# A change to a kernel

A Trainium2 kernel in raw Bass. Each change is traced through the code before it is run; then its result is given, and at the end why.

## The inputs

The reference program's inputs, by name, type and shape:

~~~text
x: float32 [4, 256, 256]
ctx_512: float32 [4, 256, 64]
L0_attn_Wv: float32 [256, 256]
L0_attn_Wg: float32 [256, 256]
L0_attn_bg: float32 [256]
L0_attn_Wq: float32 [256, 256]
L0_attn_bq: float32 [256]
L0_attn_Wo: float32 [256, 256]
L0_xattn_W_k: float32 [64, 64]
L0_xattn_b_k: float32 [64]
L0_xattn_ln_gamma: float32 [256]
L0_xattn_ln_beta: float32 [256]
L0_ffn_router_w: float32 [256, 8]
L0_ffn_gate_w: float32 [8, 256, 256]
L0_ffn_up_w: float32 [8, 256, 256]
L0_ffn_down_w: float32 [8, 256, 256]
L0_ffn_shared_gate_w: float32 [256, 256]
L0_ffn_shared_up_w: float32 [256, 256]
L0_ffn_shared_down_w: float32 [256, 256]
~~~

## The kernel

This version passes the check below. Parts that the changes do not touch are left out, as marked.

~~~python
from contextlib import ExitStack
import concourse.bass as bass
from concourse import mybir
from concourse.alu_op_type import AluOpType as ALU
ACT = mybir.ActivationFunctionType
AX = mybir.AxisListType
F32 = mybir.dt.float32
F32R = mybir.dt.float32r
BF16 = mybir.dt.bfloat16
U32 = mybir.dt.uint32
I32 = mybir.dt.int32
P = 128
LN_EPS = 1e-5
SIM_EPS = 1e-6
DECAY = 0.95
PE_ORDER = """
# ... lines 17 to 40 stand in the diff
    turned1_lo:1 memory:0 centre_kv:0 centre_kv:1 residual2:0 turned1_lo:2 memory:1 sim_stats:0
    turned1_lo:3 residual2:1 sim_scale:0 memory:2 residual3:0 sim_stats:1 residual2:2 sim_scale:1
    memory:3 turned3_lo:0 sim_stats:2 residual3:1 residual2:3 route:0 sim_scale:2 shared_hidden:0
    turned3_lo:1 sim_stats:3 residual3:2 route:1 sim_scale:3 destination:0 destination:1 residual3:3
    turned3_lo:2 shared_hidden:1 route:2 shared_add:0 turned3_lo:3 destination:2 route:3
    destination:3 shared_hidden:2 shared_add:1 slot_table:3 shared_hidden:3 shared_add:2
# ... lines 47 to 59 stand in the diff
        name, _, n = item.partition(":")
        yield name, int(n)
def decoder_kernel(nc, x, ctx_in, Wv, Wg, bg, Wq, bq, Wo, W_k, b_k, gamma, beta,
                   router_w, gate_w, up_w, down_w, sh_gate_w, sh_up_w, sh_down_w, out):
    B, S, D = x.shape
    C = ctx_in.shape[2]
    E = router_w.shape[1]
    KT = D // P
    TB = S // P
    NT = B * TB
    N = B * S
    NS = (N + E * (P - 1)) // P
# ... lines 72 to 80 left out
    TILE_RING = 2 * KT
# ... lines 82 to 86 left out
    with ExitStack() as ctx:
        def sb(name, shape, dt=F32):
            return ctx.enter_context(nc.sbuf_tensor(name, shape, dt))
        def bank(name):
            return ctx.enter_context(nc.psum_tensor(name, [P, 512], F32))
        def sem(name):
            return ctx.enter_context(nc.semaphore(name))
# ... lines 94 to 100 stand in the diff
        xT3_hi = sb("xT3_hi", [P, 2, KT, S], F32R)
        xT3_lo = sb("xT3_lo", [P, 2, KT, S], F32R)
# ... lines 103 to 110 stand in the diff
        dn_hi = sb("dn_hi", [P, E, KT, D], F32R)
        dn_lo = sb("dn_lo", [P, E, KT, D], F32R)
        kvT_all = sb("kvT_all", [C, B, S])
        kv_rows = sb("kv_rows", [P, B, KT, C])
# ... lines 115 to 121 left out
        ez = sb("ez", [P, TB, S])
        hs = xn1
# ... lines 124 to 132 left out
        ident = sb("ident", [P, P])
        below = sb("below", [P, P], BF16)
        ones = sb("ones", [P, P], BF16)
        expo = sb("expo", [P, TB])
# ... lines 137 to 143 stand in the diff
        io_s = sb("io_s", [1, NS])
        bn = sb("bn", [P, 4, B, TB, 6])
        mv = sb("mv", [P, 4, B, TB, 2])
        vareps = sb("vareps", [P, 4, B, TB])
        rstd = sb("rstd", [P, 4, B, TB])
        shift = sb("shift", [P, 4, B, TB])
        eps_row = sb("eps_row", [P, B, TB])
        nmax = sb("nmax", [P, B, TB])
        ssum = sb("ssum", [P, B, TB])
        rsum = sb("rsum", [P, B, TB])
# ... lines 154 to 159 stand in the diff
        dest_f = sb("dest_f", [P, NT])
        dest = sb("dest", [P, NT], U32)
# ... lines 162 to 171 left out
        xg = xs
        xgT_hi, xgT_lo = xT1_hi[:, :, :, 0:P], xT1_lo[:, :, :, 0:P]
        hT_hi, hT_lo = xT1_hi[:, :, :, P:2 * P], xT1_lo[:, :, :, P:2 * P]
        rh = tg
        ry = tq[:, :, :, :].rearrange("p b k s -> p (b k) s")
        bT, bU, bG, bQ, bV, bO, bS, bM = [bank(n) for n in ("bT", "bU", "bG", "bQ", "bV", "bO", "bS", "bM")]
# ... lines 178 to 184 stand in the diff
        ps_kv = bS[:, :].rearrange("p (b k c) -> p b k c", b=B, c=C)
        spare = 2 * TB * E
        def ps_row(n):
            nonlocal spare
            spare += n
            return bT[0:1, spare - n:spare]
        ntile, tile_s, te_f, offset = ps_row(E), ps_row(NS), ps_row(NS), ps_row(NS)
        psX, psH, psGU, psY = [psT, psS], [psU, psM], [bG, bQ], [psV, psO]
        x_in = [sem(f"x_in{b}") for b in range(B)]
        small_in = {n: sem(f"{n}_in") for n in ("wk", "ctx", "bk", "bias", "wo", "gamma", "beta", "rw", "shd")}
        stage_in = [sem(f"stage_in{r}") for r in range(RING)]
        unit_hi, proj_lo, unit_lo = sem("unit_hi"), sem("proj_lo"), sem("unit_lo")
        ident_raw, ident_made, below_raw, consts_made = sem("ident_raw"), sem("ident_made"), sem("below_raw"), sem("consts_made")
        dve_consts, rows_raw, rows_ready, pad_made = sem("dve_consts"), sem("rows_raw"), sem("rows_ready"), sem("pad_made")
        half_bias, rw_split = sem("half_bias"), sem("rw_split")
        KINDS = LN1, LN2, SIM, LN3 = range(4)
        bn_raw, stats, eps_added, rstd_made, negated, shift_made = ([sem(f"{n}{kind}") for kind in KINDS] for n in
                                                           ("bn_raw", "stats", "eps_added", "rstd_made", "negated", "shift_made"))
# ... lines 203 to 213 stand in the diff
                                               for n in ("ctx_t", "ctxT_made", "kv_done", "kvT_made"))
        kv_rows_done, kv_rows_made = sem("kv_rows_done"), sem("kv_rows_made")
        kv_mean_made, kv_centred, eps_row_made = sem("kv_mean_made"), [sem(f"kv_centred{h}") for h in range(2)], sem("eps_row_made")
# ... lines 217 to 223 stand in the diff
        down_done, y_made = sem("down_done"), sem("y_made")
        added = [sem(f"added{r}") for r in range(TILE_RING)]
# ... lines 226 to 232 stand in the diff
                      (rows(down_w[e]), dn_hi[:, e], dn_lo[:, e])]
        SHARED_LO = 2
# ... lines 235 to 240 left out
        def pad_regions(queue, engine, first, last):
# ... lines 242 to 244 left out
            for e in range(first, last):
                queue.dma_start(x_sorted[bass.ds(count[e - first] + e * REGION, P), :], pad[:, :]).then_inc(padded, 16)
        block = ctx.enter_context(nc.Block())
        @block.sync
        def _(sp):
            def load_x(b):
                sp.dma_start(res[:, b * TB:(b + 1) * TB, :], x[b].rearrange("(t p) d -> p t d", p=P)).then_inc(x_in[b], 16)
# ... lines 252 to 260 left out
            def load(name, dst, src, scattered_words=False):
                sp.dma_start(dst, src, allow_slow_non_contiguous=scattered_words).then_inc(small_in[name], 16)
# ... lines 263 to 278 left out
            sp.wait_ge(pad_made, 1)
            sp.dma_start(x_sorted[E * REGION:E * REGION + P, :], pad[:, :]).then_inc(padded, 16)
            for n in range(PROJ, len(units)):
                load_unit(n)
# ... lines 283 to 289 stand in the diff
            pad_regions(sp, mybir.EngineType.SP, 0, E // 2)
            def first_rows(s, n):
                _, values = nc.values_load_multi_w_load_instructions(
                    tr[0:1, bass.ds(s, n)], engines=[mybir.EngineType.SP], min_val=0, max_val=E * REGION,
                    skip_runtime_bounds_check_because="slot_table's rows start a tile of a region or the padding behind them")
                return values
            def load_rows(r, row):
                sp.dma_start(xg[:, r, :], x_sorted[bass.ds(row, P), :]).then_inc(xg_in[r], 16)
            sp.wait_ge(table_made, 1)
# ... lines 299 to 304 stand in the diff
                store_base(b)
            with sp.Fori(0, NS // TILE_RING - 1) as i:
                row = first_rows(i * TILE_RING + TILE_RING, TILE_RING)
                for q in range(TILE_RING):
                    sp.wait_ge(tx_done, i * TILE_RING + (q + 1))
                    sp.wait_ge(tid_made, i * TILE_RING + (q + 1))
                    load_rows(q, row[q])
            row = first_rows(NS - NS % TILE_RING, NS % TILE_RING)
            for q in range(NS % TILE_RING):
                sp.wait_ge(tx_done, NS - NS % TILE_RING - TILE_RING + q + 1)
                sp.wait_ge(tid_made, NS - NS % TILE_RING - TILE_RING + q + 1)
                load_rows(q, row[q])
        @block.gpsimd
        def _(pool):
            g = nc.gpsimd
            g.memset(ident[:, :], 0.0).then_inc(ident_raw, 1)
            g.memset(expo[:, :], -0.5).then_inc(ident_raw, 1)
# ... lines 322 to 335 left out
            def sim_eps(b):
                pool.wait_ge(stats[LN2], b + 1)
                g.tensor_scalar(eps_row[:, b, :], mv[:, LN2, b, :, 1], SIM_EPS / SIM_SCALE ** 2, LN_EPS * SIM_EPS / SIM_SCALE ** 2,
                                ALU.mult, ALU.add).then_inc(eps_row_made, 1)
            def rsqrt(kind, b):
                pool.wait_ge(stats[kind], b + 1)
                if kind == SIM:
                    pool.wait_ge(eps_row_made, b + 1)
                    g.tensor_tensor(vareps[:, kind, b, :], mv[:, kind, b, :, 1], eps_row[:, b, :], ALU.add).then_inc(eps_added[kind], 1)
                else:
                    g.tensor_scalar(vareps[:, kind, b, :], mv[:, kind, b, :, 1], LN_EPS, None, ALU.add).then_inc(eps_added[kind], 1)
                if kind != SIM and (kind, b) != (LN1, 0):
                    g.tensor_scalar(shift[:, kind, b, :], mv[:, kind, b, :, 0], -1.0, None, ALU.mult).then_inc(negated[kind], 1)
                pool.wait_ge(eps_added[kind], b + 1)
                g.tensor_tensor(rstd[:, kind, b, :], vareps[:, kind, b, :], expo[:, :], ALU.pow).then_inc(rstd_made[kind], 1)
                if kind != SIM and (kind, b) != (LN1, 0):
                    pool.wait_ge(negated[kind], b + 1 if kind != LN1 else b)
# ... lines 353 to 372 stand in the diff
            def weight_lo(n):
                pool.wait_ge(unit_hi, n + 1)
                g.tensor_tensor(units[n][2], stage[:, n % RING], f32(units[n][1]), ALU.subtract).then_inc(unit_lo, 1)
# ... lines 376 to 383 stand in the diff
                pool.wait_ge(tid_made, s + 1)
                pool.wait_ge(y_made, s + 1)
                g.indirect_dma_start(out_rows, bass.IndirectOffsetOnAxis(tid[:, s:s + 1], 0), ry[:, s % TILE_RING, :], None,
                                     bounds_check=N - 1, oob_is_err=False, compute_op=ALU.add).then_inc(added[s % TILE_RING], 16)
            pool.wait_ge(base_out, 16 * B)
            for s in range(NS):
                add_rows(s)
            for r in range(TILE_RING):
                pool.wait_ge(added[r], 16 * ((NS - r + TILE_RING - 1) // TILE_RING))
        @block.scalar
        def _(act):
            a = nc.scalar
            def normalise(kind, b, dst, made):
                act.wait_ge(shift_made[kind], b + 1 if kind != LN1 else b)
                for i in range(TB):
                    last = a.activation(dst[:, i, :], res[:, b * TB + i, :], ACT.Identity, bias=shift[:, kind, b, i:i + 1],
                                        scale=rstd[:, kind, b, i:i + 1])
                last.then_inc(sm[made], 1)
            def norm1(b):
                if b == 1:
                    act.wait_ge(sm["xn1_made"], 1)
# ... lines 405 to 415 stand in the diff
            def turned_wk(_):
                act.wait_ge(wk_t, 1)
                a.copy(wkT[:, :], bM[0:C, 0:C]).then_inc(wkT_made, 1)
            def turned_ctx(h):
                act.wait_ge(ctx_t[h], 1)
                if h == 0:
                    act.wait_ge(rows_ready, 1)
                a.copy(xs[0:C, 2 * h:2 * h + 2, 0:S], (psO, psS)[h][0:C]).then_inc(ctxT_made[h], 1)
            def kv_bias(h):
                act.wait_ge(kv_done[h], 1)
                act.wait_ge(small_in["bk"], 16)
                for i in range(2):
                    last = a.activation(kvT(2 * h + i), (psU, psM)[h][0:C, i, :], ACT.Identity, bias=bk[:, :],
                                        accum_out=kv_sum[:, 2 * h + i:2 * h + i + 1])
                last.then_inc(kvT_made[h], 1)
            def turned_kv(_):
                act.wait_ge(kv_rows_done, 1)
                a.copy(kv_rows[:, :, :, :], ps_kv).then_inc(kv_rows_made, 1)
            def mixed(b):
# ... lines 435 to 438 left out
            def turned1_hi(b):
# ... lines 440 to 449 left out
            def gate_tanh(b):
# ... lines 451 to 456 left out
            def query_tanh(b):
# ... lines 458 to 462 left out
                last.then_inc(sm["tq_made"], 1)
            def turned2(b):
# ... lines 465 to 467 left out
                a.copy(xT2[:, b % 2], psU).then_inc(sm["xT2_made"], 1)
            def softmax_exp(b):
                act.wait_ge(sm["z_made"], b + 1)
                if b >= 1:
                    act.wait_ge(sm["x3_made"], b * TB)
                for i in range(TB):
                    last = a.activation(ez[:, i, :], z[:, i, :], ACT.Exp, bias=nmax[:, b, i:i + 1],
                                        scale=-1.0, accum_out=ssum[:, b, i:i + 1])
                last.then_inc(sm["exp_made"], 1)
# ... lines 477 to 504 stand in the diff
                    halve_biases()
                    halved = True
                if (name, n) == ("shared_tanh", B - 1):
# ... lines 508 to 511 left out
            def rows_hi(s, r, reused):
# ... lines 513 to 515 left out
                a.copy(xgT_hi[:, r], psX[r][:, :, 0:P]).then_inc(xg_hi_made, 1)
            def tile_tanh(s, r, reused):
# ... lines 518 to 524 stand in the diff
                    act.wait_ge(down_done, s - 1)
                a.copy(hT_hi[:, r], psH[r][:, :, 0:P]).then_inc(hT_hi_made, 1)
            def result(s, r, q, n):
# ... lines 528 to 534 stand in the diff
            rows_hi(2, 0, True)
            for s in range(NS + 1):
                if s + 1 < NS:
# ... lines 538 to 547 left out
        def _(dve):
# ... lines 549 to 555 left out
            def statistics(kind, b, tile, updated=None):
                for i in range(TB):
                    if updated:
                        dve.wait_ge(sm[updated], b * TB + i + 1)
                    v.bn_stats(bn[:, kind, b, i, :], tile(i)).then_inc(bn_raw[kind], 1)
                for i in range(TB):
                    dve.wait_ge(bn_raw[kind], b * TB + i + 1)
                    last = v.bn_aggr(mv[:, kind, b, i, :], bn[:, kind, b, i, :])
                last.then_inc(stats[kind], 1)
# ... lines 565 to 567 left out
            def norm1(b):
# ... lines 569 to 573 left out
            def weight_lo(n):
# ... lines 575 to 578 left out
                v.tensor_tensor(xT1_lo[:, b % 2], psT, f32(xT1_hi[:, b % 2]), ALU.subtract).then_inc(sm["xT1_lo_made"], 1)
            def turned3_lo(b):
                dve.wait_ge(sm["xT3_hi_made"], b + 1)
                v.tensor_tensor(xT3_lo[:, b % 2], psM, f32(xT3_hi[:, b % 2]), ALU.subtract).then_inc(sm["xT3_lo_made"], 1)
# ... lines 583 to 600 left out
                    v.scalar_tensor_tensor(res[:, t, :], psO[:, i, :], MEM_SCALE, res[:, t, :], ALU.mult, ALU.add).then_inc(sm["x2_made"], 1)
# ... lines 602 to 612 left out
            def sim_scale(b):
# ... lines 614 to 616 left out
                dve.wait_ge(rstd_made[SIM], b + 1)
# ... lines 618 to 622 left out
                if b >= 1:
                    dve.wait_ge(sm["exp_made"], b)
                for i in range(TB):
                    last = v.tensor_tensor_reduce(z[:, i, :], psS[:, i, :], bet[:, :], -1.0, LARGE, ALU.add, ALU.min,
                                                  nmax[:, b, i:i + 1])
                last.then_inc(sm["z_made"], 1)
            def residual3(b):
# ... lines 630 to 640 stand in the diff
                v.tensor_reduce(mx[:, b, :], ps_lg, AX.X, ALU.max).then_inc(sm["mx_made"], 1)
                dve.wait_ge(sm["mx_made"], n)
# ... lines 643 to 645 left out
                last.then_inc(sm["cand_made"], 1)
                dve.wait_ge(sm["cand_made"], n)
                v.tensor_reduce(idx[:, :], ps_lg, AX.X, ALU.min).then_inc(sm["idx_made"], 1)
                dve.wait_ge(sm["idx_made"], n)
                v.tensor_tensor(onehot[:, b * TB:(b + 1) * TB, :], ps_lg, idx[:, :].unsqueeze(2).to_broadcast([P, TB, E]),
                                ALU.is_equal).then_inc(sm["onehot_made"], 1)
            def destination(b):
                n = b + 1
                tiles = slice(b * TB, (b + 1) * TB)
# ... lines 655 to 657 left out
                v.tensor_tensor(ps_rank, ps_rank, io_reg[:, :, :], ALU.add).then_inc(sm["row_made"], 1)
                dve.wait_ge(sm["row_made"], n)
                v.tensor_tensor(row_e[:, :, :], ps_rank, onehot[:, tiles, :], ALU.mult).then_inc(sm["row_picked"], 1)
# ... lines 661 to 663 left out
                v.tensor_copy(dest[:, tiles], dest_f[:, tiles]).then_inc(sm["dest_made"], 1)
            def slot_table(_):
                step = [0]
                dve.wait_ge(sm["rank_done"], B)
# ... lines 668 to 678 left out
                link(v.tensor_tensor(cmp_s[:, :, :], cmp_s[:, :, :], ntile.unsqueeze(1).to_broadcast([1, NS, E]), ALU.mult))
                link(v.tensor_reduce(preceding[:, :], cmp_s[:, :, :], AX.X, ALU.add))
                link(v.tensor_tensor(offset, tile_s, preceding[:, :], ALU.subtract))
                link(v.tensor_scalar(tr_f[:, :], offset, float(P), None, ALU.mult))
# ... lines 683 to 698 stand in the diff
                dve.wait_ge(rw_split, 1)
                v.tensor_tensor(rw_lo[:, :, :], rw[:, :, :], f32(rw_hi[:, :, :]), ALU.subtract).then_inc(rw_split, 1)
            steps = {"stats1": stats1, "norm1": norm1, "weight_lo": weight_lo, "turned1_lo": turned1_lo,
# ... lines 702 to 705 left out
            for name, n in steps_of(DVE_ORDER):
                steps[name](n)
                if (name, n) == ("memory", 0):
                    split_router()
            def hidden(s, r):
# ... lines 711 to 720 stand in the diff
                v.tensor_tensor(hT_lo[:, r], psH[r][:, :, 0:P], f32(hT_hi[:, r]), ALU.subtract).then_inc(hT_lo_made, 1)
            rows_lo(0, 0, 0)
# ... lines 723 to 744 left out
        def _(pe):
            T = nc.tensor
            def product(out_ap, pairs):
                terms = [(a, c) for a, _, c, _ in pairs] + [(b, c) for _, b, c, _ in pairs] + [(a, d) for a, _, _, d in pairs]
                for i, (l, r) in enumerate(terms):
                    last = T.matmul(out_ap, l, r, start=(i == 0), stop=(i == len(terms) - 1))
                return last
            def turn(ps, rows_of, done):
                for i in range(TB):
                    for k in range(KT):
                        last = T.transpose(ps[:, k, i * P:(i + 1) * P], rows_of[:, i, k * P:(k + 1) * P], ident[:, :])
                last.then_inc(sm[done], 1)
            def turn1(b):
# ... lines 758 to 760 left out
                if b >= 1:
                    pe.wait_ge(sm["xT1_lo_made"], b)
                turn(psT, xn1[:, b % 2], "t1_done")
            def turn2(b):
                pe.wait_ge(sm["x2_made"], (b + 1) * TB)
                if b == 0:
                    pe.wait_ge(kvT_made[0], 1)
                else:
# ... lines 769 to 780 stand in the diff
                pe.wait_ge(sm["xT1_lo_made"], b + 1)
                if b >= 1:
                    pe.wait_ge(sm[read], b)
# ... lines 784 to 786 left out
                last.then_inc(sm[done], 1)
            def turn_wk(_):
                pe.wait_ge(small_in["wk"], 16)
                pe.wait_ge(ident_made, 1)
                T.transpose(bM[0:C, 0:C], wk_nat[:, :], ident[0:C, 0:C]).then_inc(wk_t, 1)
# ... lines 792 to 811 left out
            def recall(b):
# ... lines 813 to 823 left out
            def context_mix(b):
# ... lines 825 to 829 left out
            def similarity(b):
# ... lines 831 to 833 left out
                else:
                    pe.wait_ge(sm["z_made"], b)
                for i in range(TB):
                    last = T.matmul(psS[:, i, :], mixT[:, b % 2, i * P:(i + 1) * P], kvT(b), start=True, stop=True)
                last.then_inc(sm["sim_done"], 1)
            def router(b):
# ... lines 840 to 851 stand in the diff
                pe.wait_ge(dve_consts, 2)
                pe.wait_ge(sm["onehot_made"], b + 1)
                if b == 0:
                    pe.wait_ge(sm["xT1_lo_made"], B)
# ... lines 856 to 861 left out
                for i in range(1, TB):
                    for t in range(first, first + i):
                        last = T.matmul(ps_rank[:, i, :], ones[:, :], onehot[:, t, :], start=False, stop=True)
                if b == B - 1:
# ... lines 866 to 888 stand in the diff
                                        start=(k == 0), stop=(k == KT - 1))
                last.then_inc(sm["sd_done"], 1)
            steps = {"turn1": turn1, "turn2": turn2, "turn3": turn3, "turn_wk": turn_wk, "turn_ctx": turn_ctx,
                     "kv": kv, "turn_kv": turn_kv, "context_mix": context_mix, "recall": recall, "similarity": similarity,
# ... lines 893 to 901 stand in the diff
            def rows_turn(s, r, q, loads, reused):
                pe.wait_ge(xg_in[q], loads * 16)
# ... lines 904 to 913 left out
            def gate_up(s, r, e, reused):
                pe.wait_ge(xg_lo_made, s + 1)
                if reused:
                    pe.wait_ge(rh_made, s - 1)
                product(psGU[r][:, :], [(xgT_hi[:, r, k, :], xgT_lo[:, r, k, :], gu_hi[:, e, k, :], gu_lo[:, e, k, :])
                                        for k in range(KT)]).then_inc(gu_done, 1)
            def hidden_turn(s, r, reused):
                pe.wait_ge(rh_made, s + 1)
# ... lines 922 to 926 left out
            def down(s, r, e, reused):
                pe.wait_ge(hT_lo_made, s + 1)
                if reused:
                    pe.wait_ge(y_made, s - 1)
                product(psY[r][:, 0, :], [(hT_hi[:, r, k, :], hT_lo[:, r, k, :], dn_hi[:, e, k, :], dn_lo[:, e, k, :])
                                          for k in range(KT)]).then_inc(down_done, 1)
            pe.wait_ge(table_made, 1)
            e = experts(0, NS)
# ... lines 935 to 945 stand in the diff
                if s < NS:
                    hidden_turn(s, s % 2, s >= 2)
                if s >= 1 and s != NS - 1:
# ... lines 949 to 973 left out
~~~

## The check

Each version is built for the chip and then run in the instruction-level simulator with its race detector on. The run must end, and the outputs must be finite and agree with the reference within bounds. A version can fail by a data race, a semaphore race, a deadlock, NaN or inf, wrong values, a read of memory that it has not written, or a refusal by the build. The simulator fills memory that was never written with NaN and refuses most reads of bytes that still belong to an earlier tile.

## Change 1, to the kernel above

~~~diff
--- before.py
+++ after.py
@@ -17,24 +17,24 @@
     turn1:0 turn_wk:0 turn_ctx:0 turn_ctx:1 gate:0 query:0 value:0 turn1:1 kv:0 kv:1 query:1 gate:1
     recall:0 turn1:2 turn_kv:0 turn2:0 value:1 context_mix:0 gate:2 similarity:0 turn1:3 recall:1
     query:2 turn2:1 value:2 context_mix:1 gate:3 similarity:1 recall:2 query:3 turn2:2 value:3
-    context_mix:2 turn3:0 similarity:2 recall:3 router:0 shared_up:0 turn2:3 router_turn:0
-    shared_gate:0 context_mix:3 turn3:1 similarity:3 router:1 rank:0 shared_gate:1 router_turn:1
-    shared_down:0 rank:1 shared_up:1 turn3:2 router:2 router_turn:2 shared_gate:2 turn3:3 rank:2
-    shared_up:2 router:3 router_turn:3 rank:3 shared_down:1 shared_gate:3 shared_up:3 shared_down:2
-    shared_down:3
+    context_mix:2 turn3:0 similarity:2 recall:3 router:0 turn2:3 shared_gu:0 context_mix:3 turn3:1
+    similarity:3 router:1 rank:0 shared_turn:0 shared_down:0 rank:1 shared_gu:1 turn3:2 router:2
+    turn3:3 rank:2 shared_gu:2 router:3 rank:3 shared_turn:1 shared_down:1 shared_gu:3 shared_turn:2
+    shared_down:2 shared_turn:3 shared_down:3
 """.split()
 ACT_ORDER = """
     weight_hi:0 weight_hi:1 turned1_hi:0 weight_hi:2 turned_ctx:0 gate_tanh:0 turned_ctx:1 norm1:1
     query_tanh:0 turned_wk:0 turned1_hi:1 weight_hi:3 norm1:2 weight_hi:4 kv_bias:0 kv_bias:1
     weight_hi:5 weight_hi:6 weight_hi:7 gate_tanh:1 turned1_hi:2 turned2:0 turned_kv:0 query_tanh:1
-    weight_hi:8 mixed:0 weight_hi:9 norm1:3 weight_hi:10 gate_tanh:2 turned1_hi:3 weight_hi:11
-    weight_hi:12 weight_hi:13 turned2:1 weight_hi:14 query_tanh:2 softmax_exp:0 mixed:1 weight_hi:15
-    weight_hi:16 weight_hi:17 weight_hi:18 gate_tanh:3 query_tanh:3 turned2:2 norm3:0 weight_hi:19
-    mixed:2 turned3_hi:0 softmax_exp:1 weight_hi:20 router_copy:0 weight_hi:21 turned2:3
-    score_tanh:0 norm3:1 shared_tanh:0 mixed:3 weight_hi:22 turned3_hi:1 softmax_exp:2 router_copy:1
-    score_tanh:1 norm3:2 softmax_exp:3 turned3_hi:2 shared_tanh:1 weight_hi:23 router_copy:2
-    weight_hi:24 norm3:3 turned3_hi:3 weight_hi:25 weight_hi:26 router_copy:3 score_tanh:2
-    weight_hi:27 weight_hi:28 shared_tanh:2 score_tanh:3 shared_tanh:3
+    weight_hi:8 mixed:0 centred:0 weight_hi:9 norm1:3 weight_hi:10 gate_tanh:2 turned1_hi:3
+    weight_hi:11 weight_hi:12 weight_hi:13 turned2:1 weight_hi:14 query_tanh:2 softmax_exp:0 mixed:1
+    centred:1 weight_hi:15 weight_hi:16 weight_hi:17 weight_hi:18 gate_tanh:3 query_tanh:3 turned2:2
+    squares:0 weight_hi:19 mixed:2 centred:2 turned3_hi:0 softmax_exp:1 weight_hi:20 weight_hi:21
+    turned2:3 score_tanh:0 squares:1 shared_tanh:0 mixed:3 centred:3 weight_hi:22 turned3_hi:1
+    softmax_exp:2 score_tanh:1 shared_turned:0 squares:2 softmax_exp:3 turned3_hi:2 shared_tanh:1
+    weight_hi:23 weight_hi:24 squares:3 turned3_hi:3 weight_hi:25 weight_hi:26 score_tanh:2
+    weight_hi:27 weight_hi:28 shared_tanh:2 score_tanh:3 shared_turned:1 shared_tanh:3
+    shared_turned:2 shared_turned:3
 """.split()
 DVE_ORDER = """
     stats1:0 norm1:0 weight_lo:0 weight_lo:1 turned1_lo:0 weight_lo:2 stats1:1 stats1:2 stats1:3
@@ -47,13 +47,13 @@
     shared_add:3
 """.split()
 POOL_ORDER = """
-    rstd1:0 rstd1:1 rstd1:2 rstd1:3 weight_lo:3 weight_lo:4 weight_lo:5 weight_lo:6 sim_eps:0
-    weight_lo:7 weight_lo:8 weight_lo:9 weight_lo:10 sim_rstd:0 weight_lo:11 weight_lo:12 sim_eps:1
-    weight_lo:13 weight_lo:14 weight_lo:15 weight_lo:16 sim_rstd:1 rstd3:0 weight_lo:17 weight_lo:18
-    weight_lo:19 sim_eps:2 sim_rstd:2 rstd3:1 weight_lo:20 scale_rows:0 weight_lo:21 weight_lo:22
-    sim_eps:3 sim_rstd:3 rstd3:2 scale_rows:1 scatter:0 rstd3:3 weight_lo:23 weight_lo:24 scatter:1
-    scale_rows:2 scatter:2 scale_rows:3 scatter:3 weight_lo:25 weight_lo:26 weight_lo:27
-    weight_lo:28
+    rstd1:0 rstd1:1 rstd1:2 rstd1:3 weight_lo:3 weight_lo:4 weight_lo:5 weight_lo:6 centre:0
+    sim_eps:0 weight_lo:7 weight_lo:8 weight_lo:9 weight_lo:10 sim_rstd:0 weight_lo:11 weight_lo:12
+    centre:1 sim_eps:1 weight_lo:13 weight_lo:14 weight_lo:15 weight_lo:16 centre:2 sim_rstd:1
+    rstd3:0 weight_lo:17 weight_lo:18 weight_lo:19 centre:3 sim_eps:2 sim_rstd:2 rstd3:1
+    weight_lo:20 row_meta:0 weight_lo:21 weight_lo:22 sim_eps:3 sim_rstd:3 rstd3:2 row_meta:1
+    scatter:0 rstd3:3 weight_lo:23 weight_lo:24 scatter:1 row_meta:2 scatter:2 row_meta:3 scatter:3
+    weight_lo:25 weight_lo:26 weight_lo:27 weight_lo:28
 """.split()
 def steps_of(order):
     for item in order:
@@ -94,7 +94,7 @@
         res = sb("res", [P, NT, D])
         xs = sb("xs", [P, NT, W])
         xn1 = sb("xn1", [P, 2, TB, D])
-        xn3 = sb("xn3", [P, 2, TB, D])
+        hrow = sb("hrow", [P, 2, TB, D])
         xT1_hi = sb("xT1_hi", [P, 2, KT, S], F32R)
         xT1_lo = sb("xT1_lo", [P, 2, KT, S], F32R)
         xT2 = sb("xT2", [P, 2, KT, S])
@@ -103,8 +103,8 @@
         gqv_hi = sb("gqv_hi", [P, PROJ, KT, D], F32R)
         gqv_lo = sb("gqv_lo", [P, PROJ, KT, D], F32R)
         wo = sb("wo", [P, KT, D])
-        shw_hi = sb("shw_hi", [P, 2, KT, D], F32R)
-        shw_lo = sb("shw_lo", [P, 2, KT, D], F32R)
+        shw_hi = sb("shw_hi", [P, KT, 2 * D], F32R)
+        shw_lo = sb("shw_lo", [P, KT, 2 * D], F32R)
         shd = sb("shd", [P, KT, D])
         gu_hi = sb("gu_hi", [P, E, KT, 2 * D], F32R)
         gu_lo = sb("gu_lo", [P, E, KT, 2 * D], F32R)
@@ -137,7 +137,6 @@
         rw = sb("rw", [P, KT, E])
         rw_hi = sb("rw_hi", [P, KT, E], F32R)
         rw_lo = sb("rw_lo", [P, KT, E], F32R)
-        lgT = sb("lgT", [E, S])
         io_e8 = sb("io_e8", [P, TB, E])
         io_reg = sb("io_reg", [P, TB, E])
         io_k = sb("io_k", [P, E, NT])
@@ -154,6 +153,11 @@
         mx = sb("mx", [P, B, TB])
         sct = sb("sct", [P, B, TB])
         score = sb("score", [P, B, TB])
+        ssq = sb("ssq", [P, B, TB])
+        half_r2 = sb("half_r2", [P, B, TB])
+        minus_m = sb("minus_m", [P, B, TB])
+        meta = sb("meta", [P, NS, 3])
+        unused = sb("unused", [P, D])
         idx = sb("idx", [P, TB])
         onehot = sb("onehot", [P, NT, E], BF16)
         row_e = sb("row_e", [P, TB, E])
@@ -178,7 +182,6 @@
         def halves(b):
             return b[:, :].rearrange("p (k n) -> p k n", k=2)
         psT, psU, psG, psQ, psV, psO, psS, psM = [halves(b) for b in (bT, bU, bG, bQ, bV, bO, bS, bM)]
-        ps_lgT = bM[0:E, 0:S]
         ps_lg = bM[:, S:S + TB * E].rearrange("p (t e) -> p t e", e=E)
         ps_rank = bT[:, 0:TB * E].rearrange("p (t e) -> p t e", e=E)
         ps_count = bT[:, TB * E:TB * E + E]
@@ -203,11 +206,11 @@
         names = ("xn1_made", "t1_done", "xT1_hi_made", "xT1_lo_made", "g_done", "q_done", "v_done",
                  "tg_made", "tq_made", "stored", "scanned", "loaded", "o_done",
                  "x2_made", "t2_done", "xT2_made", "mix_done", "mixT_made", "sim_done", "scaled",
-                 "z_made", "exp_made", "rsum_made", "x3_made", "xn3_made",
-                 "t3_done", "xT3_hi_made", "xT3_lo_made", "lgT_done", "lgT_copied", "lg_done", "lg_copied",
-                 "mx_made", "sct_made", "score_made", "xs_made", "cand_made", "idx_made", "onehot_made",
+                 "z_made", "exp_made", "rsum_made", "centred", "x3_made", "squared",
+                 "t3_done", "xT3_hi_made", "xT3_lo_made", "lg_done",
+                 "minus_made", "mean_made", "mx_made", "sct_made", "score_made", "scale_made", "meta_made", "half_r2_made", "cand_made", "idx_made", "onehot_made",
                  "rank_done", "row_made", "row_picked", "dest_summed", "dest_made",
-                 "shg_done", "shu_done", "th_made", "ht_made", "h_made", "sd_done", "base_made")
+                 "shared_done", "th_made", "ht_made", "h_made", "hs_done", "hs_made", "sd_done", "base_made")
         sm = {n: sem(n) for n in names}
         wk_t, wkT_made = sem("wk_t"), sem("wkT_made")
         ctx_t, ctxT_made, kv_done, kvT_made = ([sem(f"{n}{h}") for h in range(2)]
@@ -217,7 +220,7 @@
         table_step, counts_made, table_made = sem("table_step"), sem("counts_made"), sem("table_made")
         base_out, padded, scattered = sem("base_out"), sem("padded"), sem("scattered")
         xg_in = [sem(f"xg_in{r}") for r in range(TILE_RING)]
-        tid_made = sem("tid_made")
+        tid_made, meta_copied = sem("tid_made"), sem("meta_copied")
         tx_done, xg_hi_made, xg_lo_made = sem("tx_done"), sem("xg_hi_made"), sem("xg_lo_made")
         gu_done, rth_made, rt_made, rh_made = sem("gu_done"), sem("rth_made"), sem("rt_made"), sem("rh_made")
         th_done, hT_hi_made, hT_lo_made = sem("th_done"), sem("hT_hi_made"), sem("hT_lo_made")
@@ -226,7 +229,7 @@
         def rows(w):
             return w.rearrange("(k p) n -> p k n", p=P)
         units = [(rows(w), gqv_hi[:, i], gqv_lo[:, i]) for i, w in enumerate((Wg, Wq, Wv))]
-        units += [(rows(w), shw_hi[:, i], shw_lo[:, i]) for i, w in enumerate((sh_gate_w, sh_up_w))]
+        units += [(rows(w), shw_hi[:, :, i * D:(i + 1) * D], shw_lo[:, :, i * D:(i + 1) * D]) for i, w in enumerate((sh_gate_w, sh_up_w))]
         for e in range(E):
             units += [(rows(gate_w[e]), gu_hi[:, e, :, 0:D], gu_lo[:, e, :, 0:D]),
                       (rows(up_w[e]), gu_hi[:, e, :, D:2 * D], gu_lo[:, e, :, D:2 * D]),
@@ -283,7 +286,7 @@
                 if n == RING:
                     load("shd", shd[:, :, :], rows(sh_down_w))
             def store_base(b):
-                sp.wait_ge(sm["base_made"], b + 1)
+                sp.wait_ge(sm["base_made"], (b + 1) * TB)
                 sp.dma_start(out_rows[b * S:(b + 1) * S, :].rearrange("(t p) d -> p t d", p=P),
                              res[:, b * TB:(b + 1) * TB, :]).then_inc(base_out, 16)
             sp.wait_ge(counts_made, 1)
@@ -299,6 +302,7 @@
             row = first_rows(0, TILE_RING)
             sp.wait_ge(padded, 16 * (E + 1))
             sp.wait_ge(scattered, 16 * NT)
+            sp.wait_ge(sm["base_made"], TILE_RING)
             for q in range(TILE_RING):
                 load_rows(q, row[q])
             for b in range(B):
@@ -353,20 +357,35 @@
                     pool.wait_ge(rstd_made[kind], b + 1)
                     g.tensor_tensor(shift[:, kind, b, :], shift[:, kind, b, :], rstd[:, kind, b, :],
                                     ALU.mult).then_inc(shift_made[kind], 1)
-            def scale_rows(b):
+            def centre(b):
+                pool.wait_ge(stats[LN2], b + 1)
+                if b == 0:
+                    pool.wait_ge(rows_ready, 1)
+                g.tensor_scalar(minus_m[:, b, :], mv[:, LN2, b, :, 0], -1.0, -1.0 / S, ALU.mult, ALU.add).then_inc(sm["minus_made"], 1)
+                for i in range(TB):
+                    last = g.tensor_scalar(xs[:, b * TB + i, D + 3:D + 4], mv[:, LN2, b, i, 0:1], 1.0 / S, None, ALU.add)
+                last.then_inc(sm["mean_made"], 1)
+            def rstd3(b):
+                pool.wait_ge(sm["squared"], (b + 1) * TB)
+                g.tensor_scalar(vareps[:, LN3, b, :], ssq[:, b, :], 4.0 / D, 4.0 * LN_EPS, ALU.mult, ALU.add).then_inc(eps_added[LN3], 1)
+                pool.wait_ge(eps_added[LN3], b + 1)
+                g.tensor_tensor(rstd[:, LN3, b, :], vareps[:, LN3, b, :], expo[:, :], ALU.pow).then_inc(rstd_made[LN3], 1)
+                pool.wait_ge(rstd_made[LN3], b + 1)
+                g.tensor_tensor(half_r2[:, b, :], rstd[:, LN3, b, :], rstd[:, LN3, b, :], ALU.mult).then_inc(sm["half_r2_made"], 1)
+            def row_meta(b):
+                tiles = slice(b * TB, (b + 1) * TB)
                 pool.wait_ge(sm["sct_made"], b + 1)
+                pool.wait_ge(rstd_made[LN3], b + 1)
                 g.tensor_scalar(score[:, b, :], sct[:, b, :], 0.5, 0.5, ALU.mult, ALU.add).then_inc(sm["score_made"], 1)
                 pool.wait_ge(sm["score_made"], b + 1)
-                if b == 0:
-                    pool.wait_ge(kv_done[0], 1)
-                    pool.wait_ge(kv_done[1], 1)
-                for i in range(TB):
-                    last = g.tensor_scalar(xs[:, b * TB + i, 0:D], xn3[:, b % 2, i, :], score[:, b, i:i + 1], 1.0, ALU.mult, ALU.mult)
-                last.then_inc(sm["xs_made"], 1)
+                pool.wait_ge(rows_ready, 1)
+                g.tensor_tensor(xs[:, tiles, D + 1], score[:, b, :], rstd[:, LN3, b, :], ALU.mult).then_inc(sm["scale_made"], 1)
+                pool.wait_ge(sm["scale_made"], b + 1)
+                g.tensor_tensor(xs[:, tiles, D + 2], xs[:, tiles, D + 1], xs[:, tiles, D + 1], ALU.mult).then_inc(sm["meta_made"], 1)
             def scatter(b):
                 pool.wait_ge(sm["dest_made"], b + 1)
-                pool.wait_ge(sm["xs_made"], b + 1)
-                pool.wait_ge(rows_ready, 1)
+                pool.wait_ge(sm["meta_made"], b + 1)
+                pool.wait_ge(sm["mean_made"], b + 1)
                 for t in range(b * TB, (b + 1) * TB):
                     g.indirect_dma_start(x_sorted, bass.IndirectOffsetOnAxis(dest[:, t:t + 1], 0), xs[:, t, :], None,
                                          bounds_check=E * REGION - 1, oob_is_err=False).then_inc(scattered, 16)
@@ -376,8 +395,8 @@
             steps = {"rstd1": lambda b: rsqrt(LN1, b),
                      "sim_eps": sim_eps,
                      "sim_rstd": lambda b: rsqrt(SIM, b),
-                     "rstd3": lambda b: rsqrt(LN3, b),
-                     "scale_rows": scale_rows, "scatter": scatter, "weight_lo": weight_lo}
+                     "centre": centre, "rstd3": rstd3,
+                     "row_meta": row_meta, "scatter": scatter, "weight_lo": weight_lo}
             for name, n in steps_of(POOL_ORDER):
                 steps[name](n)
             def add_rows(s):
@@ -405,11 +424,21 @@
                 if b >= 2:
                     act.wait_ge(sm["t1_done"], b - 1)
                 normalise(LN1, b, xn1[:, b % 2], "xn1_made")
-            def norm3(b):
-                if b >= 2:
-                    act.wait_ge(sm["t3_done"], b - 1)
-                    act.wait_ge(sm["xs_made"], b - 1)
-                normalise(LN3, b, xn3[:, b % 2], "xn3_made")
+            def centred(b):
+                act.wait_ge(sm["minus_made"], b + 1)
+                act.wait_ge(sm["x2_made"], (b + 1) * TB)
+                if b == 0:
+                    act.wait_ge(kv_done[0], 1)
+                    act.wait_ge(kv_done[1], 1)
+                for i in range(TB):
+                    last = a.activation(xs[:, b * TB + i, 0:D], res[:, b * TB + i, :], ACT.Identity, bias=minus_m[:, b, i:i + 1])
+                last.then_inc(sm["centred"], 1)
+            def squares(b):
+                act.wait_ge(sm["x3_made"], (b + 1) * TB)
+                for i in range(TB):
+                    if b * TB + i >= 1:
+                        act.wait_ge(sm["squared"], b * TB + i)
+                    a.activation(unused[:, :], xs[:, b * TB + i, 0:D], ACT.Square, accum_out=ssq[:, b, i:i + 1]).then_inc(sm["squared"], 1)
             def weight_hi(n):
                 act.wait_ge(stage_in[n % RING], 16 * (n // RING + 1))
                 a.copy(units[n][1], stage[:, n % RING]).then_inc(unit_hi, 1)
@@ -477,28 +506,33 @@
             def turned3_hi(b):
                 act.wait_ge(sm["t3_done"], b + 1)
                 if b >= 2:
-                    act.wait_ge(sm["lgT_done"], b - 1)
-                    act.wait_ge(sm["shg_done"], b - 1)
-                    act.wait_ge(sm["shu_done"], b - 1)
+                    act.wait_ge(sm["lg_done"], b - 1)
+                    act.wait_ge(sm["shared_done"], (b - 1) * TB)
                 a.copy(xT3_hi[:, b % 2], psM).then_inc(sm["xT3_hi_made"], 1)
-            def router_copy(b):
-                act.wait_ge(sm["lgT_done"], b + 1)
-                if b >= 1:
-                    act.wait_ge(sm["lg_done"], b)
-                a.copy(lgT[:, :], ps_lgT).then_inc(sm["lgT_copied"], 1)
             def score_tanh(b):
                 act.wait_ge(sm["mx_made"], b + 1)
-                a.activation(sct[:, b, :], mx[:, b, :], ACT.Tanh, scale=0.5).then_inc(sm["sct_made"], 1)
+                act.wait_ge(rstd_made[LN3], b + 1)
+                for i in range(TB):
+                    last = a.activation(sct[:, b, i:i + 1], mx[:, b, i:i + 1], ACT.Tanh, scale=rstd[:, LN3, b, i:i + 1])
+                last.then_inc(sm["sct_made"], 1)
             def shared_tanh(b):
-                act.wait_ge(sm["shg_done"], b + 1)
+                act.wait_ge(rstd_made[LN3], b + 1)
+                if b >= 2:
+                    act.wait_ge(sm["hs_done"], b - 1)
+                for i in range(TB):
+                    act.wait_ge(sm["shared_done"], b * TB + i + 1)
+                    a.activation(hrow[:, b % 2, i, :], psGU[i][:, 0:D], ACT.Tanh,
+                                 scale=rstd[:, LN3, b, i:i + 1]).then_inc(sm["th_made"], 1)
+            def shared_turned(b):
+                act.wait_ge(sm["hs_done"], b + 1)
                 if b >= 2:
                     act.wait_ge(sm["sd_done"], b - 1)
-                a.activation(hs[:, b % 2], psG, ACT.Tanh, scale=0.5).then_inc(sm["th_made"], 1)
-            steps = {"norm1": norm1, "norm3": norm3, "weight_hi": weight_hi, "turned_wk": turned_wk, "turned_ctx": turned_ctx, "kv_bias": kv_bias,
+                a.copy(hs[:, b % 2], psO).then_inc(sm["hs_made"], 1)
+            steps = {"norm1": norm1, "centred": centred, "squares": squares, "weight_hi": weight_hi, "turned_wk": turned_wk, "turned_ctx": turned_ctx, "kv_bias": kv_bias,
                      "turned_kv": turned_kv, "mixed": mixed, "turned1_hi": turned1_hi, "gate_tanh": gate_tanh,
                      "query_tanh": query_tanh, "turned2": turned2, "softmax_exp": softmax_exp,
-                     "turned3_hi": turned3_hi, "router_copy": router_copy, "score_tanh": score_tanh,
-                     "shared_tanh": shared_tanh}
+                     "turned3_hi": turned3_hi, "score_tanh": score_tanh,
+                     "shared_tanh": shared_tanh, "shared_turned": shared_turned}
             halved = False
             for name, n in steps_of(ACT_ORDER):
                 if name in ("gate_tanh", "query_tanh") and not halved:
@@ -518,7 +552,8 @@
                 act.wait_ge(gu_done, s + 1)
                 if reused:
                     act.wait_ge(th_done, s - 1)
-                a.activation(rh[:, r, :], psGU[r][:, 0:D], ACT.Tanh, scale=0.5).then_inc(rth_made, 1)
+                act.wait_ge(meta_copied, s + 1)
+                a.activation(rh[:, r, :], psGU[r][:, 0:D], ACT.Tanh, scale=meta[:, s, 0:1]).then_inc(rth_made, 1)
             def hidden_hi(s, r, reused):
                 act.wait_ge(th_done, s + 1)
                 if reused:
@@ -528,7 +563,7 @@
                 act.wait_ge(down_done, s + 1)
                 if n is not None:
                     act.wait_ge(added[q], n * 16)
-                a.mul(ry[:, q, :], psY[r][:, 0, :], 0.5).then_inc(y_made, 1)
+                a.activation(ry[:, q, :], psY[r][:, 0, :], ACT.Identity, bias=meta[:, s, 2:3], scale=meta[:, s, 1:2]).then_inc(y_made, 1)
             rows_hi(0, 0, False)
             rows_hi(1, 1, False)
             tile_tanh(0, 0, False)
@@ -630,11 +665,11 @@
                 dve.wait_ge(sm["exp_made"], b + 1)
                 v.reciprocal(rsum[:, b, :], ssum[:, b, :]).then_inc(sm["rsum_made"], 1)
                 dve.wait_ge(sm["rsum_made"], b + 1)
+                dve.wait_ge(sm["centred"], b + 1)
                 for i in range(TB):
                     t = b * TB + i
-                    v.scalar_tensor_tensor(res[:, t, :], ez[:, i, :], rsum[:, b, i:i + 1], res[:, t, :],
+                    v.scalar_tensor_tensor(xs[:, t, 0:D], ez[:, i, :], rsum[:, b, i:i + 1], xs[:, t, 0:D],
                                            ALU.mult, ALU.add).then_inc(sm["x3_made"], 1)
-                statistics(LN3, b, lambda i: res[:, b * TB + i, :], "x3_made")
             def route(b):
                 n = b + 1
                 dve.wait_ge(sm["lg_done"], n)
@@ -683,16 +718,20 @@
                 v.tensor_scalar(te[:, :], te_f, E - 1.0, None, ALU.min)
                 v.scalar_tensor_tensor(tr[:, :], te_f, float(REGION), tr_f[:, :], ALU.mult, ALU.add).then_inc(table_made, 1)
             def shared_hidden(b):
-                h = hs[:, b % 2]
-                dve.wait_ge(sm["th_made"], b + 1)
-                v.scalar_tensor_tensor(h, h, 1.0, psG, ALU.add, ALU.mult).then_inc(sm["ht_made"], 1)
-                dve.wait_ge(sm["ht_made"], b + 1)
-                dve.wait_ge(sm["shu_done"], b + 1)
-                v.tensor_tensor(h, h, psQ, ALU.mult).then_inc(sm["h_made"], 1)
+                for i in range(TB):
+                    n = b * TB + i + 1
+                    h = hrow[:, b % 2, i, :]
+                    dve.wait_ge(sm["th_made"], n)
+                    v.scalar_tensor_tensor(h, h, 1.0, psGU[i][:, 0:D], ALU.add, ALU.mult).then_inc(sm["ht_made"], 1)
+                    dve.wait_ge(sm["ht_made"], n)
+                    v.scalar_tensor_tensor(h, h, 2.0, psGU[i][:, D:2 * D], ALU.mult, ALU.mult).then_inc(sm["h_made"], 1)
             def shared_add(b):
-                rows_b = res[:, b * TB:(b + 1) * TB, :]
                 dve.wait_ge(sm["sd_done"], b + 1)
-                v.scalar_tensor_tensor(rows_b, psV, 0.5, rows_b, ALU.mult, ALU.add).then_inc(sm["base_made"], 1)
+                dve.wait_ge(sm["half_r2_made"], b + 1)
+                for i in range(TB):
+                    t = b * TB + i
+                    v.scalar_tensor_tensor(res[:, t, :], psV[:, i, :], half_r2[:, b, i:i + 1], xs[:, t, 0:D],
+                                           ALU.mult, ALU.add).then_inc(sm["base_made"], 1)
             def split_router():
                 dve.wait_ge(small_in["rw"], 16)
                 v.tensor_copy(rw_hi[:, :, :], rw[:, :, :]).then_inc(rw_split, 1)
@@ -711,10 +750,11 @@
                 dve.wait_ge(rth_made, s + 1)
                 v.scalar_tensor_tensor(rh[:, r, :], rh[:, r, :], 1.0, psGU[r][:, 0:D], ALU.add, ALU.mult).then_inc(rt_made, 1)
                 dve.wait_ge(rt_made, s + 1)
-                v.tensor_tensor(rh[:, r, :], rh[:, r, :], psGU[r][:, D:2 * D], ALU.mult).then_inc(rh_made, 1)
+                v.scalar_tensor_tensor(rh[:, r, :], rh[:, r, :], 2.0, psGU[r][:, D:2 * D], ALU.mult, ALU.mult).then_inc(rh_made, 1)
             def rows_lo(s, r, q):
                 dve.wait_ge(xg_hi_made, s + 1)
                 v.tensor_tensor(xgT_lo[:, r], psX[r][:, :, 0:P], f32(xgT_hi[:, r]), ALU.subtract).then_inc(xg_lo_made, 1)
+                v.tensor_copy(meta[:, bass.ds(s, 1), :], xg[:, q:q + 1, D + 1:D + 4]).then_inc(meta_copied, 1)
                 v.tensor_copy(tid[:, bass.ds(s, 1)], xg[:, q, D:D + 1].bitcast(U32)).then_inc(tid_made, 1)
             def hidden_lo(s, r):
                 dve.wait_ge(hT_hi_made, s + 1)
@@ -769,12 +809,12 @@
                     pe.wait_ge(sm["mixT_made"], b)
                 turn(psU, res[:, b * TB:(b + 1) * TB, :], "t2_done")
             def turn3(b):
-                pe.wait_ge(sm["xn3_made"], b + 1)
+                pe.wait_ge(sm["x3_made"], (b + 1) * TB)
                 if b == 0:
                     pe.wait_ge(kvT_made[1], 1)
                 else:
                     pe.wait_ge(sm["onehot_made"], b)
-                turn(psM, xn3[:, b % 2], "t3_done")
+                turn(psM, xs[:, b * TB:(b + 1) * TB, 0:D], "t3_done")
             def project(b, w, ps, done, read):
                 pe.wait_ge(proj_lo, w + 1)
                 pe.wait_ge(sm["xT1_hi_made"], b + 1)
@@ -840,12 +880,9 @@
                 pe.wait_ge(rw_split, 2)
                 pe.wait_ge(sm["xT3_hi_made"], b + 1)
                 pe.wait_ge(sm["xT3_lo_made"], b + 1)
-                product(ps_lgT, [(rw_hi[:, k, :], rw_lo[:, k, :], xT3_hi[:, b % 2, k, :], xT3_lo[:, b % 2, k, :])
-                                 for k in range(KT)]).then_inc(sm["lgT_done"], 1)
-            def router_turn(b):
-                pe.wait_ge(sm["lgT_copied"], b + 1)
-                for i in range(TB):
-                    last = T.transpose(ps_lg[:, i, :], lgT[:, i * P:(i + 1) * P], ident[0:E, 0:E])
+                for i in range(TB):
+                    last = product(ps_lg[:, i, :], [(xT3_hi[:, b % 2, k, i * P:(i + 1) * P], xT3_lo[:, b % 2, k, i * P:(i + 1) * P],
+                                                     rw_hi[:, k, :], rw_lo[:, k, :]) for k in range(KT)])
                 last.then_inc(sm["lg_done"], 1)
             def rank(b):
                 pe.wait_ge(consts_made, 1)
@@ -866,23 +903,34 @@
                     for t in range(NT):
                         last = T.matmul(ps_count, ones[:, :], onehot[:, t, :], start=(t == 0), stop=(t == NT - 1))
                 last.then_inc(sm["rank_done"], 1)
-            def shared(b, w, ps, done, read):
-                pe.wait_ge(unit_lo, w + 1)
+            def shared_gu(b):
+                pe.wait_ge(unit_lo, SHARED_LO)
                 pe.wait_ge(sm["xT3_hi_made"], b + 1)
                 pe.wait_ge(sm["xT3_lo_made"], b + 1)
-                pe.wait_ge(sm[read], B)
-                if b >= 1:
-                    pe.wait_ge(sm["h_made"], b)
-                for m in range(KT):
-                    last = product(ps[:, m, :], [(shw_hi[:, w, k, m * P:(m + 1) * P], shw_lo[:, w, k, m * P:(m + 1) * P],
-                                                  xT3_hi[:, b % 2, k, :], xT3_lo[:, b % 2, k, :]) for k in range(KT)])
-                last.then_inc(sm[done], 1)
+                if b == 0:
+                    pe.wait_ge(sm["tg_made"], B)
+                    pe.wait_ge(sm["tq_made"], B)
+                for i in range(TB):
+                    if b >= 1:
+                        pe.wait_ge(sm["h_made"], (b - 1) * TB + i + 1)
+                    product(psGU[i][:, :], [(xT3_hi[:, b % 2, k, i * P:(i + 1) * P], xT3_lo[:, b % 2, k, i * P:(i + 1) * P],
+                                             shw_hi[:, k, :], shw_lo[:, k, :]) for k in range(KT)]).then_inc(sm["shared_done"], 1)
+            def shared_turn(b):
+                pe.wait_ge(sm["h_made"], (b + 1) * TB)
+                if b == 0:
+                    pe.wait_ge(sm["x2_made"], B * TB)
+                else:
+                    pe.wait_ge(sm["hs_made"], b)
+                for i in range(TB):
+                    for k in range(KT):
+                        last = T.transpose(psO[:, k, i * P:(i + 1) * P], hrow[:, b % 2, i, k * P:(k + 1) * P], ident[:, :])
+                last.then_inc(sm["hs_done"], 1)
             def shared_down(b):
                 pe.wait_ge(small_in["shd"], 16)
-                pe.wait_ge(sm["h_made"], b + 1)
+                pe.wait_ge(sm["hs_made"], b + 1)
                 pe.wait_ge(sm["loaded"], B)
                 if b >= 1:
-                    pe.wait_ge(sm["base_made"], b)
+                    pe.wait_ge(sm["base_made"], b * TB)
                 for i in range(TB):
                     for k in range(KT):
                         last = T.matmul(psV[:, i, :], hs[:, b % 2, k, i * P:(i + 1) * P], shd[:, k, :],
@@ -893,9 +941,8 @@
                      "gate": lambda b: project(b, 0, psG, "g_done", "tg_made"),
                      "query": lambda b: project(b, 1, psQ, "q_done", "tq_made"),
                      "value": lambda b: project(b, 2, psV, "v_done", "loaded"),
-                     "router": router, "router_turn": router_turn, "rank": rank,
-                     "shared_gate": lambda b: shared(b, 0, psG, "shg_done", "tg_made"),
-                     "shared_up": lambda b: shared(b, 1, psQ, "shu_done", "tq_made"),
+                     "router": router, "rank": rank,
+                     "shared_gu": shared_gu, "shared_turn": shared_turn,
                      "shared_down": shared_down}
             for name, n in steps_of(PE_ORDER):
                 steps[name](n)
@@ -935,11 +982,11 @@
             pe.wait_ge(unit_lo, len(units) - PROJ)
             rows_turn(0, 0, 0, 1, False)
             rows_turn(1, 1, 1, 1, False)
-            pe.wait_ge(sm["h_made"], B)
+            pe.wait_ge(sm["h_made"], B * TB)
             gate_up(0, 0, e[0], False)
             rows_turn(2, 0, 2, 1, True)
             gate_up(1, 1, e[1], False)
-            pe.wait_ge(sm["base_made"], B)
+            pe.wait_ge(sm["base_made"], B * TB)
             for s in range(NS + 1):
                 if s == NS - 1:
                     down(s - 1, (s - 1) % 2, e[s - 1], True)
~~~

### Trace

1. Hunks in order.
 - The PE, ACT and Pool order strings change. `router_turn`, `shared_gate`, `shared_up`, `router_copy`, `norm3` and `scale_rows` go. `shared_gu`, `shared_turn`, `shared_turned`, `centred`, `squares`, `centre` and `row_meta` come.
 - Buffers: `xn3` becomes `hrow`; `shw_hi/lo` become [P,KT,2D]; `lgT` and `ps_lgT` go; `ssq`, `half_r2`, `minus_m`, `meta`, `unused` come.
 - Semaphores follow; `base_made`, `h_made`, `th_made` and `ht_made` now count tiles. `meta_copied` is new.
 - SP: new `base_made` waits. Pool: `centre`, `rstd3`, `row_meta`, `scatter`.
 - ACT: `centred`, `squares`, `score_tanh`, `shared_tanh`, `shared_turned`; scale and bias from `meta`.
 - DVE: residual3 lands in `xs`; shared steps go per tile; `rows_lo` copies `meta`.
 - PE: `turn3` reads `xs`; the router writes `ps_lg` directly; banks bG, bQ, bO are used by the shared expert.

2. Sizes. The two-way `halves` of 512 columns and the psO transposes fit S=D=256, KT=TB=2, and so TILE_RING=4. B appears as 4 in the orders, so NT=8. SBUF: `hrow` equals `xn3` (4096 bytes per partition) and `unused` equals `lgT` (1024). Three [P,4,2] buffers add 96 bytes and `meta` adds 12·NS bytes. Growth is small.

3. Do the new columns of `xs` exist? `xs[:, ..., D+3:D+4]` needs W of at least D+4. W, and the initial fill of `xs` and `pad`, stand in left-out lines; the verdict does not rest on them. For real tokens D+1, D+2 and D+3 are all written before `scatter`, which waits `meta_made` and `mean_made`.

4. Algebra. `minus_m` = -m-1/S; the softmax row sums to 1 over S=D columns, so `xs` after residual3 has mean zero. `vareps` = 4·ssq/D + 4·eps, hence `rstd[LN3]` = r/2. Shared: tanh(g·r/2), then h = 2(1+t)·g·u, times `half_r2` = r²/4, gives r²·g·u·(1+t)/2, the SiLU product. Routed: column D+1 = score·r/2 and D+2 is its square, giving the same form. Column D+3 = m+1/S is the bias of `result`, so each token's routed row restores the mean once, while the base holds the centred row. The argmax is unchanged by a positive row factor, and `score_tanh` scales by r/2 where 0.5 stood. The values agree.

5. `xs` as scratch for ctxT: may `centred(0)` overwrite it too early? It waits `kv_done[0]` and `kv_done[1]`. `centre(0)` waits `rows_ready` before D+3, and ACT passed `rows_ready` in `turned_ctx(0)`. residual3 waits `centred` b+1 before its in-place update. Closed.

6. `xg = xs`: loads overwrite tiles 0 to 3. Each engine's last readers are turn3, squares, scatter and shared_add. SP waits `scattered` 16·NT and `base_made` 4. shared_add(1) waited `sd_done` 2 (PE past turn3:1) and `half_r2_made` 2 (after squares 0 and 1). shared_add for b=2,3 reads tiles 4 to 7, which the ring never touches. Closed by `sp.wait_ge(sm["base_made"], TILE_RING)`.

7. Later ring reuse: SP waits `tid_made`, not `meta_copied`. Can the meta copy still be reading? It is issued just before the tid copy on DVE, whose queue the Trainium skill calls strict FIFO, and the skill's DRAIN account has the next op start only after the pipe empties. The increment rides on the later op's completion. Its data is settled: `xg_hi_made` follows the load through PE and ACT. `meta[:, s]` has its own slot per s, so nothing rewrites it. ACT waits `meta_copied` s+1 in `tile_tanh`, and `result(s)` comes later on that queue, after `down_done` s+1.

8. Bank M. The router writes columns S onward, over half of psM. It waits `xT3_hi_made` and `xT3_lo_made`, the last readers. turn3(b) waits `onehot_made` b, after the DVE reads of `ps_lg`. Does the second tile's start clear hurt the first? The groups run one after another; the clear touches bits, not data, so tile 0's finished sums stay. ACT no longer reads bM for the router.

9. Banks G and Q. shared_gu(0) waits `tg_made` and `tq_made` at B. For b=2, i=1 it waits `h_made` 1·2+2 = 4, the last DVE read of bQ for b=1. ACT reads after `shared_done` n, DVE after `th_made` n, so each bank passes PE, ACT, DVE in turn. The second op waits `ht_made` n, covering the same-engine read-after-write. Each DVE op has one PSUM input.

10. Bank O. shared_turn(0) waits `x2_made` 8, the last read of psO in residual2; later calls wait `hs_made` b. The routed `down` into psO follows shared_down(3), which waited `hs_made` 4. psV: `loaded` B, then `base_made` b·TB, then `base_made` 8 before the loop.

11. SBUF reuse. `hrow`: shared_tanh(b≥2) waits `hs_done` b-1. `hs` (= xn1): shared_turned(b≥2) waits `sd_done` b-1, and its `hs_done` wait puts it after all turn1. `xT3_hi`: turned3_hi(2) waits `lg_done` 1 and `shared_done` 2; turned3_hi(3) waits 2 and 4. `unused`: each square waits the one before it. `shw`: Pool units 3 and 4 give `unit_lo` 2 = `SHARED_LO`.

12. Deadlock, early part. centred:0 needs centre:0, behind Pool weight_lo:6; weight_hi:6 is earlier on ACT. centred:1 needs weight_hi:12, earlier. centred:2 needs weight_lo:16 (weight_hi:16 earlier) and LN2 statistics of b=2; DVE before residual2:2 needs exp 1, centred 1 and similarity:1, all earlier. The lines of those statistics are left out, but `sim_eps` already uses them. centred:3 needs rstd3:0 (squares:0), weight_hi:19 and residual2:3, whose predecessor residual3:1 needs exp 2 and centred 2. All are earlier.

13. Deadlock, middle. score_tanh:0 needs route:0, router:0, turned3_lo:0: clear. shared_turned:0 needs shared_turn:0, after rank:0 with `h_made` 2 from shared_hidden:0, fed by shared_tanh:0. softmax_exp:3 needs sim_scale:3 and Pool sim_rstd:3, behind row_meta:0 (score_tanh:0) and weight_lo:22 (weight_hi:22): earlier. turned3_hi:2 needs turn3:2, behind shared_down:0 and shared_gu:1 (`h_made` 1, 2): met.

14. Deadlock, end. PE shared_gu:2 needs `h_made` 3, 4 from shared_hidden:1, and ACT shared_tanh:1 precedes. shared_tanh:2 needs `hs_done` 1. shared_turned:1 needs shared_turn:1 after rank:3; route:3 on DVE needs router:3: met. DVE shared_add:1 needs shared_down:1, fed by shared_turned:1, which stands before shared_tanh:3. shared_tanh:3 needs shared_gu:3, which needs `h_made` 6 from shared_hidden:2: met. What ACT does in the `if` for shared_tanh:3 is left out. slot_table:3 precedes shared_hidden:3 on DVE and needs none of the last two shared_turned steps, so a wait on it would be met.

15. Pool self-dependencies. eps to rstd waits `eps_added`, rstd to `half_r2` waits `rstd_made`, score waits `score_made`, D+1 to D+2 waits `scale_made`. Does `scatter` see the DVE body of `xs`? rstd3(b) waited `squared`, which followed `x3_made`. Each changed semaphore is incremented by one engine, and every printed wait uses the new tile counts.

16. Weighing. No fault was followed to a failure. The riskiest new access is the reload of `xs` tiles 0 to 3 while shared_add still uses `xs` as residual; `sp.wait_ge(sm["base_made"], TILE_RING)` closes it. What remains is the unseen row width W, the ACT lines in the `if` for shared_tanh:3, and near-tie routing changes from the rescaled logits. The forecast is that the version passes.

Verdict before the run: it passes the check (chance of passing: 83 in 100).

### Result

The version passed the check.

## Why change 1 passed

A near version failed with a data race:

~~~text
PsumBankConflict: PSUM bank conflict (core 0): Activation WRITE(bT) and the earlier DVE READ(bT) both use PSUM bank 0, partitions 0-31, and nothing orders them: the earlier instruction is DVE instruction #121 and engine Activation is only synchronized with DVE instructions through #118.
Prior Instruction I-1337 : DVE TensorReduce wait:S[cand_made]>=1 out=[dt.float32@idx_set:[[2, 128], [1, 2]]] in=[dt.float32@bT_set+128:[[512, 128], [8, 2], [1, 8]]] op=AluOpType.min axis=AxisListType.X  update:S[idx_made]++1
[cut]
~~~

From that version to this one (the hunks that bear on the fault; 2 others are left out):

~~~diff
--- before.py
+++ after.py
@@ -158,4 +158,5 @@
         minus_m = sb("minus_m", [P, B, TB])
         meta = sb("meta", [P, NS, 3])
+        unused = sb("unused", [P, D])
         idx = sb("idx", [P, TB])
         onehot = sb("onehot", [P, NT, E], BF16)
@@ -182,9 +183,8 @@
             return b[:, :].rearrange("p (k n) -> p k n", k=2)
         psT, psU, psG, psQ, psV, psO, psS, psM = [halves(b) for b in (bT, bU, bG, bQ, bV, bO, bS, bM)]
-        ps_lg = bT[:, P:P + TB * E].rearrange("p (t e) -> p t e", e=E)
+        ps_lg = bM[:, S:S + TB * E].rearrange("p (t e) -> p t e", e=E)
         ps_rank = bT[:, 0:TB * E].rearrange("p (t e) -> p t e", e=E)
         ps_count = bT[:, TB * E:TB * E + E]
         ps_kv = bS[:, :].rearrange("p (b k c) -> p b k c", b=B, c=C)
-        unused = bT[:, S:2 * S]
         spare = 2 * TB * E
         def ps_row(n):
@@ -436,10 +436,8 @@
             def squares(b):
                 act.wait_ge(sm["x3_made"], (b + 1) * TB)
-                if b == 0:
-                    act.wait_ge(sm["xT1_lo_made"], B)
                 for i in range(TB):
                     if b * TB + i >= 1:
                         act.wait_ge(sm["squared"], b * TB + i)
-                    a.activation(unused, xs[:, b * TB + i, 0:D], ACT.Square, accum_out=ssq[:, b, i:i + 1]).then_inc(sm["squared"], 1)
+                    a.activation(unused[:, :], xs[:, b * TB + i, 0:D], ACT.Square, accum_out=ssq[:, b, i:i + 1]).then_inc(sm["squared"], 1)
             def weight_hi(n):
                 act.wait_ge(stage_in[n % RING], 16 * (n // RING + 1))
@@ -816,5 +814,5 @@
                     pe.wait_ge(kvT_made[1], 1)
                 else:
-                    pe.wait_ge(sm["xT3_lo_made"], b)
+                    pe.wait_ge(sm["onehot_made"], b)
                 turn(psM, xs[:, b * TB:(b + 1) * TB, 0:D], "t3_done")
             def project(b, w, ps, done, read):
@@ -883,8 +881,4 @@
                 pe.wait_ge(sm["xT3_hi_made"], b + 1)
                 pe.wait_ge(sm["xT3_lo_made"], b + 1)
-                if b == 0:
-                    pe.wait_ge(sm["xT1_lo_made"], B)
-                else:
-                    pe.wait_ge(sm["onehot_made"], b)
                 for i in range(TB):
                     last = product(ps_lg[:, i, :], [(xT3_hi[:, b % 2, k, i * P:(i + 1) * P], xT3_lo[:, b % 2, k, i * P:(i + 1) * P],
~~~

The easiest place to break was one PSUM bank shared by ACT and the router's DVE chain. The near version placed both `unused = bT[:, S:2 * S]` and `ps_lg = bT[:, P:P + TB * E]` in bT. Its message names an Activation WRITE(bT) against DVE #121, the `min` TensorReduce at `bT_set+128` that waits `cand_made` at 1, so `route(0)`.

ACT was synchronized only through #118. That is likely the `mx_made` reduce, awaited by `score_tanh:0` just before `squares:1`; the message as printed here, which is cut, does not name the ACT instruction. Disjoint columns do not help: the Trainium skill's PSUM page states the rule by bank and quadrant, and the message applies it.

In the passing version `unused = sb("unused", [P, D])` takes the Square output out of PSUM, and `ps_lg` lies in bM. ACT still reads bM in `turned3_hi`, but that waits `t3_done`, and `turn3(b)` first does `pe.wait_ge(sm["onehot_made"], b)`. The step that increments `onehot_made` is the last DVE read of `ps_lg`. In the other direction, the router waits `xT3_hi_made` and `xT3_lo_made` before writing bM. So each handover of bM among PE, ACT and DVE is ordered.

The trace in hindsight. The forecast was right. Step 8 decided it, with `onehot_made` guarding bM; step 11 ordered the writes to `unused` but did not say that its being SBUF is what avoids a bank conflict, and step 16 named the `xs` reload as riskiest instead.

Step 7 is false where it says "the next op start only after the pipe empties": the Trainium skill adds that a next op which is not held starts earlier. In-order issue on DVE remains, and the simulator accepted `tid_made` as cover for the meta copy; that settles nothing about the chip.

Steps 3 and 14 left W and the ACT lines in the `if` for `shared_tanh:3` open. The pass settles both for this check, and the near-tie routing doubt of step 16 for its inputs.

To carry over. When a change adds an ACT result nobody reads, or moves logits to another PSUM bank, list every engine touching that bank and check that a wait covers the last DVE read, here `onehot_made` rather than the earlier `mx_made`; disjoint columns do not separate them.
